# A change to a kernel

A Trainium2 kernel in raw Bass. Each change is traced through the code before it is run; then its result is given, and at the end why.

## The inputs

From the reference program:

~~~python
kernel_name = 'mk_adaln_d2_jaxref_r8_7bc368'
~~~

The reference program's inputs, by name, type and shape:

~~~text
L0_attn_hidden_states: float32 [1, 2048, 128]
L0_attn_q_w: float32 [1024, 128]
L0_attn_k_w: float32 [256, 128]
L0_attn_v_w: float32 [256, 128]
L0_attn_o_w: float32 [128, 1024]
L0_attn_dw_r: float32 [128, 1, 7]
L0_attn_pw_r: float32 [128, 128]
L0_attn_dw_i: float32 [128, 1, 7]
L0_attn_pw_i: float32 [128, 128]
L0_attn_gate_w: float32 [128, 128]
L0_attn_alpha_raw: float32 [1]
L0_ffn_w1_w: float32 [512, 128]
L0_ffn_w1_s: float32 [512]
L0_ffn_w2_w: float32 [512, 128]
L0_ffn_w2_s: float32 [512]
L0_ffn_h1_w: float32 [512, 512]
L0_ffn_h1_s: float32 [512]
L0_ffn_h2_w: float32 [512, 512]
L0_ffn_h2_s: float32 [512]
L0_ffn_w3_w: float32 [128, 512]
L0_ffn_w3_s: float32 [128]
L0_c: float32 [1, 128]
L0_wmod: float32 [128, 768]
L1_attn_qkv_w: float32 [384, 128]
L1_attn_qkv_b: float32 [384]
L1_attn_fc_w: float32 [128, 128]
L1_attn_fc_b: float32 [128]
L1_ffn_rw1: float32 [128, 512]
L1_ffn_rb1: float32 [512]
L1_ffn_rw2: float32 [512, 8]
L1_ffn_rb2: float32 [8]
L1_ffn_W1: float32 [8, 128, 512]
L1_ffn_b1: float32 [8, 512]
L1_ffn_W2: float32 [8, 512, 128]
L1_ffn_b2: float32 [8, 128]
L1_c: float32 [1, 128]
L1_wmod: float32 [128, 768]
~~~

## The kernel

This version passes the check below. Parts that the changes do not touch are left out, as marked.

~~~python
from collections import namedtuple
from contextlib import ExitStack
import numpy as np
import concourse.bass as bass
from concourse import mybir
F32 = mybir.dt.float32
F32R = mybir.dt.float32r
BF16 = mybir.dt.bfloat16
I32 = mybir.dt.int32
ALU = mybir.AluOpType
ACT = mybir.ActivationFunctionType
AX = mybir.AxisListType.X
P = 128
TOK = 2048
NT = TOK // P
TB = TOK // 512
# ... lines 17 to 23 left out
FF = 512
FB = FF // P
# ... lines 26 to 32 left out
CONSTS = [("ident", 128), ("before", 64), ("ones", 128), ("lo_q", 1), ("lo_k", 1), ("one_rows", 1)]
MODS = [("c", 2), ("wmod0", 768), ("wmod1", 768), ("dft", 4 * M), ("idft", 128), ("mask_row", 128),
        ("mask_col", 512)]
SPECTRAL = [("qw", 1024), ("kw", 256), ("vw", 256), ("ow", 1024), ("dw_r", KS), ("dw_i", KS), ("pw_r", 128),
            ("pw_i", 128), ("gate_w", 128), ("alpha", 1)]
FFN = [("w1", 512), ("w2", 512), ("h1", 2048), ("h2", 2048), ("w3", 512), ("s1", 4), ("s2", 4), ("hs1", 4),
# ... lines 39 to 41 left out
MOE = [("rw1", 512), ("rb1", 4), ("rw2", 32), ("rb2", 8), ("ew1", EXP * FF), ("eb1", EXP * FB),
       ("ew2", EXP * FF), ("eb2", 128)]
ROUTER = [("rw1", 512), ("rb1", 4), ("rw2", 32), ("rb2", 8), ("eb2", 128), ("eb1", EXP * FB)]
# ... lines 45 to 49 left out
SEMS = """x_in consts_in mods_in spectral_in ffn_in attn_in moe_in sigmoids silu_ready mod_ready vec stats ln_var ln_std
ln_z zT_ready hT_ready hT_first hT_second w_first w_second weight_split af_ready ah_ready bh_ready hb_free diag_ready tables bcast_ready bcast_copied dft_ready spec_copied dc_ready qkv_ready q_copied
kv_copied g_ready conv_step gelu_ready pw_ready pw_step y_ready
mask_ready s_ready s_max s_neg s_exp s_rcp p_ready pT_ready pT_copied o_ready o_copied aT_ready low_step
yT_ready yT_copied idft_ready x1_ready u_ready t_ready ug_ready a_ready h_ready b_ready w3_ready w3_scaled
# ... lines 55 to 61 left out
def adaln_pair(nc, x_in, consts_in, mods_in, spectral_in, ffn_in, attn_in, moe_in, out):
    with ExitStack() as ctx:
        def sb(name, shape, dt=F32, where=ctx, side=None):
            return where.enter_context(nc.sbuf_tensor(name, shape, dt, side=side))
        sem = namedtuple("Semaphores", SEMS)(*[ctx.enter_context(nc.semaphore(n)) for n in SEMS])
        ps = ctx.enter_context(nc.psum_tensor("ps", [P, 8, 512], F32))
# ... lines 68 to 71 left out
        CW = sb("CW", [P, width(CONSTS)])
# ... lines 73 to 92 left out
        gb = sb("gb", [P, 5, P])
        hcol = sb("hcol", [P, 2])
        fcg = sb("fcg", [P, P])
        hs = sb("hs", [P, FB])
        ss = sb("ss", [P, FB])
# ... lines 98 to 111 left out
        with l0:
            FW = sb("FW", [P, width(FFN)], where=l0)
            spectral = ExitStack()
            with spectral:
                DW = sb("DW", [P, width(MODS)], where=spectral)
                SW = sb("SW", [P, width(SPECTRAL)], where=spectral)
# ... lines 118 to 137 left out
            w1_ = [sb(f"w1_{i}", [P, 2, FF], F32R, where=l0, side="right") for i in range(2)]
            h1_ = [sb(f"h1_{i}", [P, FB * FF], F32R, where=l0, side="right") for i in range(2)]
            h2_ = [sb(f"h2_{i}", [P, FB * FF], F32R, where=l0) for i in range(2)]
            tanh_t = sb("tanh_t", [P, 2, 512], where=l0)
            ug = sb("ug", [P, 2, 512], where=l0)
            af = sb("af", [P, 2, 512], where=l0)
            bf = sb("bf", [P, 2, 512], where=l0)
            act_a = [sb(f"act_a{i}", [P, FB, 512], F32R, where=l0) for i in range(2)]
            act_b = [sb(f"act_b{i}", [P, FB, 512], F32R, where=l0) for i in range(2)]
            act_c = sb("act_c", [P, FB, 512], where=l0)
# ... lines 148 to 151 left out
        rw1_ = [sb(f"rw1_{i}", [P, FF], F32R, side="right") for i in range(2)]
        OnT = sb("OnT", [P, 2, 512], side="right")
        zx = sb("zx", [P, NT, 2, ROW], side="right")
        rh = sb("rh", [P, 2, FB, 512], side="right")
# ... lines 156 to 179 left out
        with l2:
# ... lines 181 to 199 left out
            w = sb("w", [P, 5, 2, FF], where=l2)
            own_expert = sb("own_expert", [P, TILES, EXP], where=l2)
            b1_parts = sb("b1_parts", [P, TILES, FB, EXP], where=l2)
            b1 = sb("b1", [P, TILES, FB], where=l2)
            w1h = sb("w1h", [P, 2, FF], F32R, where=l2)
            w1l = sb("w1l", [P, 2, FF], F32R, where=l2)
# ... lines 206 to 210 left out
            eh = sb("eh", [P, 2, FB, SLOTS], where=l2)
# ... lines 212 to 220 left out
        cw, dw_, sw, fw, aw, mw = (columns(t, p) for t, p in ((CW, CONSTS), (DW, MODS), (SW, SPECTRAL), (FW, FFN),
# ... lines 222 to 229 left out
        def cols(i, size):
            return slice(i * size, (i + 1) * size) if isinstance(i, int) else bass.ts(i, size)
        def due(count):
            return not isinstance(count, int) or count > 0
# ... lines 234 to 237 left out
        turns = [("nat", k, pair) for k in range(19) for pair in range(2)] + [("rows", 0)] \
            + [("nat", k, pair) for k in range(19, LEAD) for pair in range(2)]
        for s in range(256):
# ... lines 241 to 246 left out
            if s % 16 == rows_kt and s < 240:
                turns.append(("rows", s // 16 + 1))
        turns.append(("turn", 16))
        turn_at = {t: i for i, t in enumerate(turns)}
# ... lines 251 to 253 left out
        w_in = (sem.w_in0, sem.w_in1, sem.w_in2, sem.w_in3, sem.w_in4)
        read_in = (sem.read_in0, sem.read_in1, sem.read_in2, sem.read_in3, sem.read_in4)
        added = (sem.added0, sem.added1)
        tiles_read = [(TILES + 4 - n) // 5 for n in range(5)]
        row_at, choice_at, tile_at, limit_at, base_at, lower_at = 0, 32, 34, 57, 65, 73
        w1_at = width(MOE[:4])
# ... lines 260 to 266 stand in the diff
            at = turn_at[what]
            return 2 * (at % 2) if at <= last_nat else at % 2
        first_turn, last_turn = turn_bank("turn", 15), turn_bank("turn", 16)
        z_bank, rh_bank = (2, 3, 2, 3), (4, 5, 7, 6)
        reads = [sum(t[0] != "rows" for t in turns[:i + 1]) for i in range(len(turns))]
        def turn_read(*what):
            return reads[turn_at[what]]
        def wait_turn(engine, *what):
            at = turn_at[what]
            behind = at - 2 if at <= last_nat else at - 1
            if behind >= 0:
# ... lines 278 to 284 stand in the diff
        items = [("stack", n) for n in range(20)] + [("value", u) for u in range(NT // 2)] \
            + [("stack", n) for n in range(20, len(stacks))]
        item_at = {item: i for i, item in enumerate(items)}
        def between(part_):
            total = len(items) - early
            return items[early + total * part_ // (2 * LEAD):early + total * (part_ + 1) // (2 * LEAD)]
        def item_bank(*what):
            return 4 + item_at[what] % 4
        def wait_item_bank(engine, *what):
            if item_at[what] >= 4:
                kind, n = items[item_at[what] - 4]
                if kind == "value":
                    engine.wait_ge(sem.v_copied, n + 1)
                elif n < early:
# ... lines 299 to 305 stand in the diff
            at = norm_no(k, t) - 1
            return sum(b - a + 1 for _, a, b in norms[:at]) + 2 + t - norms[at][1]
        groups = [(ri, j) for ri in range(2) for j in range(KV)]
        low_bank = (0, 1, 4, 5)
        mod_cols = modv[:, :].rearrange("p (k three) -> p k three", three=3)
        shift, gate_raw = mod_cols[:, :, 0], mod_cols[:, :, 2]
        block_ = ctx.enter_context(nc.Block())
        @block_.sync
        def _(sp):
# ... lines 315 to 318 left out
            sp.dma_start(FW[:, :], ffn_in).then_inc(sem.ffn_in, 16)
# ... lines 320 to 322 left out
            sp.dma_start(MW[:, w1_at + P:w1_at + P + EXP * FB], moe_in[:, b1_at:b1_at + EXP * FB]).then_inc(sem.moe_in, 16)
# ... lines 324 to 335 left out
            def expert_weights(i):
# ... lines 337 to 339 left out
                sp.dma_start(w[:, i % 5, :, :], experts[:, :, bass.ds(e * FF, FF)]).then_inc(w_in[i % 5], 16)
# ... lines 341 to 365 left out
        def _(pool):
# ... lines 367 to 381 left out
            pool.wait_ge(sem.vec, 19)
            pool.tensor_scalar(diag[:, 2, :], ident, gv[:, 2:3], None, ALU.mult).then_inc(sem.diag_ready, 1)
            pool.tensor_tensor(hcol[:, 0:1], gv[:, 2:3], cv[:, 2:3], ALU.mult).then_inc(sem.vec, 1)
            pool.tensor_tensor(hcol[:, 1:2], gv[:, 2:3], modv[:, 6:7], ALU.mult).then_inc(sem.vec, 1)
            pool.wait_ge(sem.vec, 21)
            pool.tensor_scalar(diag[:, 3, :], ident, hcol[:, 0:1], None, ALU.mult).then_inc(sem.diag_ready, 1)
# ... lines 388 to 399 stand in the diff
                pool.tensor_copy(Qb[:, hg, :], Qs[:, hg, cols(qb, 512)]).then_inc(sem.q_filled, 1)
            def split_max(grp):
                at = 3 * grp
                pool.wait_ge(sem.m_top, grp + 1)
                if grp:
                    pool.wait_ge(sem.bank_ready, turn_at["rows", grp - 1] + 1)
# ... lines 406 to 409 left out
                pool.tensor_tensor(m2[:, :, 4:8], m2[:, :, 0:4], mhi[:, :].bitcast(F32).rearrange("p (q g) -> p q g", g=G4),
                                   ALU.subtract).then_inc(sem.m_step, 1)
            def stack(n):
                kq, hg, tb = stacks[n]
                pool.wait_ge(sem.kq_hi, n + 1)
                pool.wait_ge(sem.kq_full, n + 1 - early)
                pool.tensor_tensor((Ks, Qs)[kq][:, hg, tb * 512:tb * 512 + 512], full[:, n % 4, :], hi[:, n % 4, :].bitcast(F32),
                                   ALU.subtract).then_inc(sem.kq_done, 1)
# ... lines 418 to 424 left out
            pool.wait_ge(sem.kq_done, early)
# ... lines 426 to 431 left out
            pool.wait_ge(sem.kq_done, len(stacks))
            pool.wait_ge(sem.bcast_copied, 2)
            pool.tensor_tensor(fcg[:, :], aw["fc"], gb[:, 2, :], ALU.mult).then_inc(sem.gains_made, 1)
            pool.wait_ge(sem.ln_z, rows_made(2, 15))
            pool.wait_ge(sem.zT_ready, TB * 2)
            for b in range(TB):
                part_z, xt = z[:, 4 * b:4 * b + 4, :], x[:, 4 * b:4 * b + 4, :]
                pool.tensor_tensor(part_z, part_z, wide(gb[:, 3, :], [P, 4, P], 1), ALU.mult).then_inc(sem.z_scaled, 1)
                pool.tensor_tensor(xt, xt, wide(gb[:, 4, :], [P, 4, P], 1), ALU.add).then_inc(sem.z_scaled, 1)
# ... lines 441 to 443 left out
                split_max(grp)
                if grp <= 12:
                    fill((grp - 1) // 4 + 1, (grp - 1) % 4)
            pool.wait_ge(sem.index_real, 1)
            for c in range(2):
                pool.tensor_copy(zx[:, :, c, P], index_f[:, row_at + NT * c:row_at + NT * c + NT]).then_inc(sem.row_made, 1)
# ... lines 450 to 456 stand in the diff
                pool.wait_ge(sem.hT_first, TB + b + 1)
                block = slice(512 * b, 512 * b + 512)
                pool.tensor_tensor(hT1[1][:, block], hT[:, block], hT1[0][:, block].bitcast(F32), ALU.subtract) \
                    .then_inc(sem.hT_second, 1)
            pool.wait_ge(sem.row_made, 4)
            pool.wait_ge(sem.buf_zero, 16 * 11)
# ... lines 463 to 476 left out
        def _(act):
# ... lines 478 to 483 left out
            def ln_std(k, t=0):
                no = norm_no(k, t)
                mine = slice(*norms[no - 1][1:])
                act.wait_ge(sem.ln_var, no)
                act.activation(sd[:, mine], ve[:, mine], ACT.Sqrt).then_inc(sem.ln_std, 1)
            def ln_out(k, b):
                act.wait_ge(sem.zT_ready, TB * (k - 1) + b + 1)
                at = turned_bank(k, b)
                act.activation(hT[:, 512 * b:512 * b + 512], bank(at), ACT.Identity,
                               bias=modv[:, 3 * k:3 * k + 1], scale=cv[:, k:k + 1]).then_inc(sem.hT_ready, 1)
                if k != 2:
                    first = (hT0 if k == 1 else hT1)[0]
                    act.activation(first[:, 512 * b:512 * b + 512], bank(at), ACT.Identity,
                                   bias=modv[:, 3 * k:3 * k + 1], scale=cv[:, k:k + 1]) \
                       .then_inc(sem.hT_first, 1)
            ln_std(0)
# ... lines 500 to 508 left out
            for n in range(4):
                act.wait_ge(sem.qkv_ready, n + 1)
                act.activation(QT[:, 2 * n:2 * n + 2, :], bank(4 + n).rearrange("p (b n) -> p b n", b=2),
                               ACT.Copy).then_inc(sem.q_copied, 1)
            act.wait_ge(sem.qkv_ready, 5)
            act.wait_ge(sem.zero_set, 2)
            for half in range(2):
                rows = slice(64 * half, 64 * half + 64)
                act.activation(Kp[rows, :, half::2, :],
                               ps[rows, 0, :].rearrange("p (j r n) -> p r j n", j=2, r=2), ACT.Copy) \
                   .then_inc(sem.kv_copied, 1)
            act.wait_ge(sem.qkv_ready, 6)
            act.activation(Vl[:, :, :], bank(1).rearrange("p (r n) -> p r n", r=2), ACT.Copy) \
# ... lines 522 to 534 left out
            for i, (ri, j) in enumerate(groups):
                act.wait_ge(sem.pT_ready, i + 1)
                act.activation(PT[:, i % 2, :], bank(2 + i % 2), ACT.Copy).then_inc(sem.pT_copied, 1)
# ... lines 538 to 540 left out
                rows = slice(64 * (j % 2), 64 * (j % 2) + 64)
                act.activation(OT[rows, 4 * (j // 2):4 * (j // 2) + 4, ri, :],
                               ps[rows, 2 + i % 2, :].rearrange("p (b n) -> p b n", b=4), ACT.Copy) \
                   .then_inc(sem.o_copied, 1)
            for ri in range(2):
                act.wait_ge(sem.conv_step, 2 * KS - 1 + ri)
                act.activation(cacc[:, ri, :, :], cacc[:, ri, :, :], ACT.Gelu).then_inc(sem.gelu_ready, 1)
            for b in range(4):
                act.wait_ge(sem.yT_ready, b + 1)
# ... lines 550 to 561 stand in the diff
                for fb in range(FB):
                    act.wait_ge(sem.u_ready, 4 * tb + fb + 1)
                    act.activation(tanh_t[:, fb % 2, :], bank(fb % 2), ACT.Tanh, scale=hs[:, fb:fb + 1]) \
# ... lines 565 to 573 stand in the diff
                    if due(4 * tb + ob - 1):
                        act.wait_ge(sem.b_ready, 4 * tb + ob - 1)
                    act.activation(bf[:, ob % 2, :], bank(4 + ob % 2), ACT.Gelu, scale=fw["hs1"][:, ob:ob + 1]) \
                       .then_inc(sem.hb_free, 1)
            def ffn_c(tb, then=None):
                for ob in range(FB):
                    if ob == 2 and then:
                        then()
                    act.wait_ge(sem.h_ready, 8 * tb + 4 + ob + 1)
# ... lines 583 to 598 stand in the diff
                ffn_c(tb)
            ffn_b(TB - 1)
            ffn_c(TB - 1, lambda: ln_std(2))
            act.activation(idle_s[:, 2:3], cw["ones"][:, 0:1], ACT.Sqrt).then_inc(sem.tables, 1)
            for b in range(3):
                ln_out(2, b)
            ln_std(2, 12)
            act.wait_ge(sem.attn_in, 16)
            def stack(n):
                kq, hg, tb = stacks[n]
# ... lines 609 to 613 left out
                if n >= early:
                    act.activation(full[:, n % 4, :], bank(item_bank("stack", n)), ACT.Identity,
                                   bias=(kb_one, aw["qb1"])[kq][:, hg:hg + 1]).then_inc(sem.kq_full, 1)
            def value_tiles(u):
# ... lines 618 to 620 left out
                act.activation(V[:, 2 * u:2 * u + 2, :].rearrange("p t (h w) -> p t h w", w=VW)[:, :, :, 0:D1],
                               bank(item_bank("value", u)).rearrange("p (t h w) -> p t h w", t=2, w=VW)[:, :, :, 0:D1],
                               ACT.Copy).then_inc(sem.v_copied, 1)
            def copy_max_rows(grp):
                act.wait_ge(sem.bank_ready, turn_at["rows", grp] + 1)
                if due(grp):
                    act.wait_ge(sem.mrow_in, 32 * grp)
                act.activation(mT[:, :], ps[0:8, turn_bank("rows", grp), :], ACT.Copy).then_inc(sem.rows_read, 1)
            def exps(s):
                if s % 16 == (rows_kt + 1) % 16 and 0 < s < 240:
                    copy_max_rows(s // 16 + 1)
                for g in range(G4):
                    if s % 16 == 2 and g == 0 and s > 16:
                        act.wait_ge(sem.pv_ready, 16 * (s // 16))
                        act.activation(U[:, :], bank(6), ACT.Copy).then_inc(sem.u_copied, 1)
                    n = 4 * s + g
                    if g == 0:
                        if due(s - 3):
                            act.wait_ge(sem.pv_ready, s - 3)
# ... lines 640 to 649 stand in the diff
                for kind, n in between(part_):
                    (stack if kind == "stack" else value_tiles)(n)
                if part_ == 37:
                    copy_max_rows(0)
            for s in range(256):
                if s == 2:
                    act.wait_ge(sem.kq_done, len(stacks))
                exps(s)
            act.wait_ge(sem.pv_ready, 256)
            act.activation(U[:, :], bank(6), ACT.Copy).then_inc(sem.u_copied, 1)
            def modulated(b):
                act.wait_ge(sem.zT_ready, TB * 2 + b + 1)
                block = slice(512 * b, 512 * b + 512)
                act.activation(hT1[0][:, block], bank(z_bank[b]), ACT.Identity, bias=modv[:, 9:10], scale=cv[:, 3:4]) \
                   .then_inc(sem.hT_first, 1)
                act.activation(hT[:, block], bank(z_bank[b]), ACT.Identity, bias=modv[:, 9:10], scale=cv[:, 3:4]) \
                   .then_inc(sem.hT_ready, 1)
# ... lines 667 to 672 left out
            ln_std(3)
# ... lines 674 to 677 left out
            ln_std(3, 12)
# ... lines 679 to 682 left out
            for tb in range(1, TB):
                for fb in range(FB):
# ... lines 685 to 695 left out
            def hidden(i):
# ... lines 697 to 700 left out
                for fb in range(FB):
# ... lines 702 to 715 left out
            for tb in range(TB):
# ... lines 717 to 719 left out
                act.activation(gtT[:, tb % 2, :], ps[0:8, 6 + tb % 2, :], ACT.Copy).then_inc(sem.gtT_copied, 1)
# ... lines 721 to 726 left out
        def _(pe):
# ... lines 728 to 781 left out
            for i, (ri, j) in enumerate(groups):
# ... lines 783 to 801 left out
            for ri in range(2):
                pe.wait_ge(sem.gelu_ready, ri + 1)
                for half in range(2):
                    n = 2 * ri + half
                    pe.matmul(ps[:, 4 + n, 0:16 * NH_], sw[("pw_r", "pw_i")[ri]],
                              cacc[:, ri, 16 * half:16 * half + 16, :].rearrange("p c f -> p (c f)"),
# ... lines 808 to 820 left out
            def unread(to, count):
                for _ in range(count):
                    pe.matmul(bank(to), ident, aw["kw1"], start=True, stop=True)
            unread(1, 4)
            def z_transposes(k, b):
                pe.wait_ge(sem.ln_z, rows_made(k, 4 * b + 3))
# ... lines 827 to 834 stand in the diff
            def three(to, w, v, start, stop):
                pe.matmul(to, w[0], v[0], start=start, stop=False)
                pe.matmul(to, w[0], v[1], start=False, stop=False)
                return pe.matmul(to, w[1], v[0], start=False, stop=stop)
            def both(parts, *where):
                return [p[where] for p in parts]
            every = slice(None)
            def ffn_up(tb):
                v = both(hT0, every, cols(tb, 512))
                for fb in range(FB):
                    if due(4 * tb + fb - 1):
                        pe.wait_ge(sem.af_ready, 4 * tb + fb - 1)
# ... lines 847 to 855 stand in the diff
                        if ob == 0:
                            pe.wait_ge(ready, 4 * tb + fb + 1)
                        col = fb * FF + ob * P
                        last = three(bank(4 + ob % 2), both(w, every, slice(col, col + P)),
                                     both(src, every, fb), fb == 0, fb == FB - 1)
                    last.then_inc(sem.h_ready, 1)
            def ffn_down(tb):
# ... lines 863 to 865 left out
                for qt in range(4):
                    for fb in range(FB):
                        last = pe.matmul(ps[:, 6, qt * P:qt * P + P], act_c[:, fb, qt * P:qt * P + P],
                                         fw["w3"][:, fb * P:fb * P + P], start=(fb == 0), stop=(fb == FB - 1))
                last.then_inc(sem.w3_ready, 1)
            pe.wait_ge(sem.hT_second, 1)
            pe.wait_ge(sem.w_second, 3)
            ffn_up(0)
            pe.wait_ge(sem.diag_ready, 4)
# ... lines 875 to 889 stand in the diff
                ffn_down(tb - 1)
                ffn_up(tb + 1)
                ffn_hidden(tb, 1)
            ffn_hidden(TB - 1, 0)
            ffn_down(TB - 2)
            ffn_hidden(TB - 1, 1)
            ffn_down(TB - 1)
            for b in range(3):
                z_transposes(2, b)
            def stack(n):
                kq, hg, tb = stacks[n]
# ... lines 901 to 910 left out
            def nat(k, pair):
# ... lines 912 to 918 left out
                for g in (2 * pair, 2 * pair + 1):
                    rows = slice(32 * g, 32 * g + 32)
                    last = pe.matmul(bank(turn_bank("nat", k, pair) + g % 2), Qb[rows, hg, qt * P:qt * P + P],
                                     Ks[rows, hg, c * 512:c * 512 + 512], start=True, stop=True)
                last.then_inc(sem.bank_ready, 1)
            def max_rows(grp):
                pe.wait_ge(sem.m_step, 3 * (grp + 1))
                wait_turn(pe, "rows", grp)
                for qt in range(4):
                    last = pe.transpose(ps[0:8, turn_bank("rows", grp), qt * P:qt * P + P], m2[:, qt, :], ident)
# ... lines 929 to 935 left out
            def values(s, half):
                hg, kt = s // 16 % 4, s % 16
                if kt == 0 and half == 0:
                    if due(s // 16):
                        pe.wait_ge(sem.u_copied, s // 16)
                queries = slice(256 * half, 256 * half + 256)
                for g in range(G4):
                    if half == 0:
                        pe.wait_ge(sem.exp_done, 4 * s + g + 1)
                    col = (4 * hg + g) * VW
                    last = pe.matmul(ps[32 * g:32 * g + VW, 6, queries], V[:, kt, col:col + VW],
                                     probs[:, 4 * ((s + 2) % 4) + g, queries], start=(kt == 0 and half == 0),
                                     stop=(kt == 15 and half == 1), skip_group_check=True)
                if half:
# ... lines 950 to 954 left out
            def keep_warm():
                for g in (2, 3):
                    rows = slice(32 * g, 32 * g + 32)
                    pe.matmul(bank(g), Ks[rows, 0, 0:P], Ks[rows, 0, 0:512], start=True, stop=True)
# ... lines 959 to 986 left out
            def step(s):
# ... lines 988 to 990 left out
                def scores(g):
# ... lines 992 to 994 left out
                    rows = slice(32 * g, 32 * g + 32)
                    pe.matmul(score(n), Ks[rows, hg, kt * P:kt * P + P], Qb[rows, hg, :],
# ... lines 997 to 1014 left out
                    values(s - 2, 1)
                if kt == turn_kt and s > 16:
                    turn_outputs(s // 16)
                if kt == rows_kt and s < 240:
                    max_rows(s // 16 + 1)
# ... lines 1020 to 1028 stand in the diff
            pe.wait_ge(sem.kq_done, early)
            for k in range(LEAD):
                for half in range(2):
                    nat(k, half)
                    for kind, n in between(2 * k + half):
                        (stack if kind == "stack" else value_tiles)(n)
                if k == 18:
                    max_rows(0)
            pe.wait_ge(sem.kq_full, len(stacks) - 3 - early)
            unread(item_bank("stack", len(stacks) - 4), 3)
            pe.wait_ge(sem.kq_full, len(stacks) - early)
# ... lines 1040 to 1045 left out
            for s in (254, 255):
                for half in range(2):
                    values(s, half)
            pe.wait_ge(sem.aux_ready, 3)
            turn_outputs(16)
            def turn_z(b):
                pe.wait_ge(sem.ln_z, rows_made(3, 4 * b + 3))
                if b > 1:
                    pe.wait_ge(sem.hT_ready, TB * 2 + b - 1)
                for i in range(4):
# ... lines 1056 to 1062 stand in the diff
                        pe.wait_ge(sem.rh_copied, 4 * tb + fb - 3)
                    three(bank(rh_bank[fb]), both(rw1_, every, slice(fb * P, fb * P + P)), both(hT1, every, cols(tb, 512)),
                          True, True).then_inc(sem.rh_ready, 1)
            def router_scores(tb):
                pe.wait_ge(sem.rh_copied, 4 * tb + 4)
                pe.wait_ge(sem.aux_ready, 4)
                if tb > 1:
                    pe.wait_ge(sem.sc_read, tb - 1)
                for qt in range(4):
                    for fb in range(FB):
                        last = pe.matmul(ps[:, tb % 2, qt * EXP:qt * EXP + EXP], rh[:, tb % 2, fb, qt * P:qt * P + P],
                                         mw["rw2"][:, fb * EXP:fb * EXP + EXP], start=(fb == 0), stop=(fb == FB - 1))
                last.then_inc(sem.sc_ready, 1)
            def places(tb):
                pe.wait_ge(sem.moe_consts, 1)
                pe.wait_ge(sem.index_real, 1)
                if tb < 2:
# ... lines 1080 to 1086 stand in the diff
                          start=True, stop=False, skip_group_check=True)
                for q in range(3):
                    pe.matmul(to[:, q + 1:4, :], cw["ones"], wide(picks[:, 4 * tb + q, :], [P, 3 - q, EXP], 1),
                              start=False, stop=False, skip_group_check=True)
                for b in range(tb):
                    pe.matmul(to, cw["ones"], wide(part[:, b, :], [P, 4, EXP], 1), start=False, stop=False, skip_group_check=True)
# ... lines 1093 to 1137 left out
            unread(1, 8)
# ... lines 1139 to 1145 left out
            def up(i):
                pe.wait_ge(sem.w1_lo, i + 1)
                pe.wait_ge(sem.gl_ready, i + 1)
                for fb in range(FB):
                    if i:
                        pe.wait_ge(sem.eh_copied, 4 * (i - 1) + fb + 1)
                    at = slice(fb * P, fb * P + P)
                    three(up_bank(fb)[:, 0:SLOTS], (w1h[:, i % 2, at], w1l[:, i % 2, at]), (ghh[:, i % 2, :], ghl[:, i % 2, :]), True, True) \
                        .then_inc(sem.eh_ready, 1)
            def down(i):
# ... lines 1156 to 1159 left out
                for q in range(2):
                    for fb in range(FB):
                        last = pe.matmul(ps[:, 2 + i % 2, q * P:q * P + P], eh[:, i % 2, fb, q * P:q * P + P],
                                         w[:, i % 5, 1, fb * P:fb * P + P], start=(fb == 0), stop=(fb == FB - 1))
# ... lines 1164 to 1183 left out
        def _(dve):
# ... lines 1185 to 1190 left out
            def variance(k, t=0):
                no = norm_no(k, t)
                first, last = norms[no - 1][1:]
                dve.wait_ge(sem.stats, 32 * k + 2 * last)
                dve.tensor_scalar(ve[:, first:last], mv[:, first:last, 1], 1e-5, None, ALU.add).then_inc(sem.ln_var, 1)
            def inverse(k, t=0):
                no = norm_no(k, t)
                mine = slice(*norms[no - 1][1:])
                dve.wait_ge(sem.ln_std, no)
                dve.reciprocal(rstd[:, mine], sd[:, mine]).then_inc(sem.ln_z, 1)
                dve.wait_ge(sem.ln_z, rows_made(k, norms[no - 1][1]) - 1)
            def normal(k, first, last):
                for t in range(first, last):
                    to = z[:, t, :] if k < 3 else zx[:, t, 0, 0:P]
                    dve.tensor_scalar(to, x[:, t, :], mv[:, t, 0:1], rstd[:, t:t + 1],
                                      ALU.subtract, ALU.mult).then_inc(sem.ln_z, 1)
            def ln(k):
                variance(k)
                inverse(k)
                normal(k, 0, NT)
# ... lines 1211 to 1239 left out
            dve.tensor_tensor(alx[:, :], gv[:, 0:1], alg[:, :], ALU.subtract).then_inc(sem.vec, 1)
# ... lines 1241 to 1289 left out
            dve.wait_ge(sem.ffn_in, 16)
            for i in range(2):
                dve.tensor_copy(w1_[0][:, i, :], fw[("w1", "w2")[i]]).then_inc(sem.w_first, 1)
                dve.wait_ge(sem.w_first, i + 1)
                dve.tensor_tensor(w1_[1][:, i, :], fw[("w1", "w2")[i]], w1_[0][:, i, :].bitcast(F32),
                                  ALU.subtract).then_inc(sem.w_second, 1)
            dve.tensor_copy(h1_[0][:, :], fw["h1"]).then_inc(sem.w_first, 1)
            dve.wait_ge(sem.w_first, 3)
            dve.tensor_tensor(h1_[1][:, :], fw["h1"], h1_[0][:, :].bitcast(F32), ALU.subtract) \
# ... lines 1299 to 1309 left out
            for n in range(4):
                ri, c = n // 2, slice(16 * (n % 2), 16 * (n % 2) + 16)
# ... lines 1312 to 1322 left out
            dve.wait_ge(sem.ffn_in, 16)
            dve.wait_ge(sem.attn_in, 16)
            dve.wait_ge(sem.consts_in, 16)
            dve.tensor_tensor(w3g[:, :], fw["s3"], gv[:, 1:2], ALU.mult).then_inc(sem.vec, 1)
# ... lines 1327 to 1331 left out
            dve.tensor_scalar(hs[:, :], fw["s1"], 0.5, None, ALU.mult).then_inc(sem.vec, 1)
            dve.wait_ge(sem.vec, 14)
            dve.tensor_tensor(ss[:, :], hs[:, :], fw["s2"], ALU.mult).then_inc(sem.vec, 1)
# ... lines 1335 to 1341 left out
            dve.tensor_tensor(fcbg[:, :], fcb_all[:, :], gv[:, 2:3], ALU.mult).then_inc(sem.vec, 1)
            dve.wait_ge(sem.vec, 19)
            def add_spectral(b):
                dve.wait_ge(sem.idft_ready, b + 1)
                xt = x[:, 4 * b:4 * b + 4, :]
                dve.tensor_tensor(xt, tiles4(bank((5 + b) % 8)), xt, ALU.add).then_inc(sem.x1_ready, 1)
# ... lines 1348 to 1357 stand in the diff
                dve.tensor_tensor(hT0[1][:, block], hT[:, block], hT0[0][:, block].bitcast(F32),
# ... lines 1359 to 1373 stand in the diff
                    dve.tensor_tensor(act_a[1][:, fb, :], af[:, fb % 2, :], act_a[0][:, fb, :].bitcast(F32),
                                      ALU.subtract).then_inc(sem.a_ready, 1)
                for fb in range(FB):
                    n = 4 * tb + fb + 1
                    dve.wait_ge(sem.t_ready, n)
                    dve.scalar_tensor_tensor(out=ug[:, fb % 2, :], in0=tanh_t[:, fb % 2, :], scalar=1.0,
                                             in1=bank(fb % 2), op0=ALU.add, op1=ALU.mult).then_inc(sem.ug_ready, 1)
                    dve.wait_ge(sem.ug_ready, n)
                    if due(n - 2):
                        dve.wait_ge(sem.a_ready, n - 2)
# ... lines 1384 to 1394 stand in the diff
            def ffn_out(tb):
                dve.wait_ge(sem.w3_ready, tb + 1)
                if due(tb):
                    dve.wait_ge(sem.x2_ready, tb)
                dve.tensor_tensor(w3t[:, :, :], tiles4(bank(6)), wide(gb[:, 0, :], [P, 4, P], 1),
                                  ALU.mult).then_inc(sem.w3_scaled, 1)
                dve.wait_ge(sem.w3_scaled, tb + 1)
# ... lines 1402 to 1412 stand in the diff
            with dve.Fori(1, TB - 1) as tb:
                ffn_b(tb)
                ffn_out(tb - 1)
                ffn_gates(tb + 1)
            ffn_b(TB - 1)
            ffn_out(TB - 2)
# ... lines 1419 to 1421 left out
            variance(2)
            inverse(2)
            normal(2, 0, 12)
# ... lines 1425 to 1427 left out
            variance(2, 12)
            inverse(2, 12)
            normal(2, 12, NT)
# ... lines 1431 to 1462 left out
            for n in range(early):
                kq, hg, tb = stacks[n]
                dve.wait_ge(sem.kq_ready, n + 1)
                dve.wait_ge(sem.kq_hi, n + 1)
                if kq:
                    dve.scalar_tensor_tensor(out=Qb[:, hg, :], in0=bank(item_bank("stack", n)), scalar=aw["qb1"][:, hg:hg + 1],
                                             in1=hi[:, n % 4, :].bitcast(F32), op0=ALU.add, op1=ALU.subtract).then_inc(sem.first_filled, 1)
                dve.scalar_tensor_tensor(out=(Ks, Qs)[kq][:, hg, tb * 512:tb * 512 + 512], in0=bank(item_bank("stack", n)),
                                         scalar=(kb_one, aw["qb1"])[kq][:, hg:hg + 1], in1=hi[:, n % 4, :].bitcast(F32),
                                         op0=ALU.add, op1=ALU.subtract).then_inc(sem.kq_done, 1)
# ... lines 1473 to 1477 left out
            dve.wait_ge(sem.kq_full, len(stacks) - early)
# ... lines 1479 to 1484 left out
            dve.tensor_tensor(eb2g[:, :], mw["eb2"][0:EXP, :], gb[0:EXP, 1, :], ALU.mult).then_inc(sem.moe_consts, 1)
# ... lines 1486 to 1540 left out
            variance(3)
            normalise(16)
            inverse(3)
            normal(3, 0, 4)
            turned(3)
            normal(3, 4, 8)
            residual(3)
            variance(3, 12)
            normal(3, 8, 12)
            inverse(3, 12)
            normal(3, 12, 16)
# ... lines 1552 to 1563 left out
                              cw["before"].rearrange("p (e j) -> p e j", e=EXP), ALU.mult).then_inc(sem.tab_step, 1)
# ... lines 1565 to 1579 left out
            dve.tensor_tensor(first_f[:, :], numbers, first_f[:, :], ALU.subtract).then_inc(sem.tab_step, 1)
# ... lines 1581 to 1586 left out
            def weights(i):
# ... lines 1588 to 1592 left out
                dve.tensor_tensor(w1l[:, i % 2, :], w[:, i % 5, 0, :], w1h[:, i % 2, :].bitcast(F32), ALU.subtract) \
                   .then_inc(sem.w1_lo, 1)
            def second_rows(i):
# ... lines 1596 to 1599 left out
                dve.tensor_tensor(ghl[:, i % 2, :], gh[:, i % 2, :], ghh[:, i % 2, :].bitcast(F32), ALU.subtract) \
                   .then_inc(sem.gl_ready, 1)
            def b1_table():
# ... lines 1603 to 1606 left out
                dve.tensor_tensor(b1_parts[:, :, :, :], wide(own_expert[:, :, :], [P, TILES, FB, EXP], 2),
                                  wide(mw["eb1"].rearrange("p (e f) -> p f e", f=FB), [P, TILES, FB, EXP], 1), ALU.mult).then_inc(sem.b1_step, 1)
                dve.wait_ge(sem.b1_step, 2)
                dve.tensor_reduce(b1[:, :, :], b1_parts[:, :, :, :], AX, ALU.add).then_inc(sem.b1_step, 1)
            def gates(part_):
                if part_ == 0:
                    dve.tensor_reduce(top[:, :], sc[:, :, :], AX, ALU.max).then_inc(sem.gate_step, 1)
                    dve.wait_ge(sem.gate_step, 1)
                    dve.tensor_tensor(sc[:, :, :], sc[:, :, :], wide(top[:, :], [P, NT, EXP], 2), ALU.subtract).then_inc(sem.gate_step, 1)
# ... lines 1616 to 1637 left out
            for i in range(TILES):
# ... lines 1639 to 1645 left out
                dve.tensor_tensor(ye[:, i % 2, :, :], ps[:, 2 + i % 2, 0:SLOTS].rearrange("p (q d) -> p q d", q=2),
                                  wide(gb[:, 1, :], [P, 2, P], 1), ALU.mult).then_inc(sem.scaled, 1)
# ... lines 1648 to 1663 left out
def _pack(pack, parts):
    cols = []
    for name, n in pack:
        a = np.asarray(parts[name], np.float32)
# ... lines 1668 to 1686 left out
        "before": np.tile(np.tril(np.ones((EXP, EXP)), -1).reshape(1, -1), (P, 1)),
# ... lines 1688 to 1699 left out
def kernel(**inputs):
# ... lines 1701 to 1714 left out
    ffn = {
        "w1": i["L0_ffn_w1_w"].T, "w2": i["L0_ffn_w2_w"].T, "h1": _blocks(i["L0_ffn_h1_w"].T),
        "h2": _blocks(i["L0_ffn_h2_w"].T), "w3": _blocks(i["L0_ffn_w3_w"].T), "s1": _columns(i["L0_ffn_w1_s"]),
# ... lines 1718 to 1733 left out
    moe = {
# ... lines 1735 to 1737 left out
        "ew2": _blocks(i["L1_ffn_W2"].reshape(EXP * FF, P)), "eb2": i["L1_ffn_b2"],
    }
    arrays = {
        "x_in": np.ascontiguousarray(i["L0_attn_hidden_states"].reshape(TOK, P)),
        "consts_in": _pack(CONSTS, consts), "mods_in": _pack(MODS, mods), "spectral_in": _pack(SPECTRAL, spectral),
        "ffn_in": _pack(FFN, ffn), "attn_in": _pack(ATTN, attn), "moe_in": _pack(MOE, moe),
# ... lines 1744 to 1751 left out
~~~

## The check

Each version is built for the chip and then run in the instruction-level simulator with its race detector on. The run must end, and the outputs must be finite and agree with the reference within bounds. A version can fail by a data race, a semaphore race, a deadlock, NaN or inf, wrong values, a read of memory that it has not written, or a refusal by the build. The simulator fills memory that was never written with NaN and refuses most reads of bytes that still belong to an earlier tile.

## Change 1, to the kernel above

~~~diff
--- before.py
+++ after.py
@@ -260,7 +260,7 @@
         b1_at, w2_at, b2_at = width(MOE[:5]), width(MOE[:6]), width(MOE[:7])
         experts = moe_in[:, w1_at:w1_at + 2 * (w2_at - w1_at)].rearrange("p (k c) -> p k c", k=2)
         def turned_bank(k, b):
-            return ((1, 4, 7, 6), (1, 2, 3, 0))[k - 1][b]
+            return ((1, 2, 6, 7), (1, 2, 3, 0))[k - 1][b]
         def up_bank(fb):
             return bank((0, 1, 4, 5)[fb])
         def turn_bank(*what):
@@ -278,7 +278,7 @@
                 engine.wait_ge(sem.bank_read, reads[behind])
                 if turns[behind][0] == "rows":
                     engine.wait_ge(sem.rows_read, turns[behind][1] + 1)
-        stacks = [(0, 0, tb) for tb in range(TB)] + [(1, 0, 0)] + [(0, 1, tb) for tb in range(TB)] \
+        stacks = [(0, 0, tb) for tb in range(TB - 1)] + [(1, 0, 0), (0, 0, TB - 1)] + [(0, 1, tb) for tb in range(TB)] \
             + [(1, hg, 0) for hg in range(1, HG)] + [(0, hg, tb) for hg in range(2, HG) for tb in range(TB)] \
             + [(1, hg, tb) for hg in range(HG) for tb in range(1, TB)]
         early = 5
@@ -299,7 +299,7 @@
                     engine.wait_ge(sem.kq_done, n + 1)
                 else:
                     engine.wait_ge(sem.kq_full, n + 1 - early)
-        norms = [(k, a, b) for k, parts in enumerate((((0, 16),), ((0, 4), (4, 8), (8, 12), (12, 16)), ((0, 12), (12, 16)), ((0, 12), (12, 16)))) for a, b in parts]
+        norms = [(k, a, b) for k, parts in enumerate((((0, 16),), ((0, 4), (4, 16)), ((0, 12), (12, 16)), ((0, 12), (12, 16)))) for a, b in parts]
         def norm_no(k, t):
             return 1 + [m == k and a <= t < b for m, a, b in norms].index(True)
         def rows_made(k, t):
@@ -388,12 +388,20 @@
             pool.tensor_tensor(hcol[:, 1:2], hcol[:, 1:2], fcbg[:, 0:1], ALU.add).then_inc(sem.vec, 1)
             pool.wait_ge(sem.vec, 22)
             pool.tensor_scalar(diag[:, 4, :], ident, hcol[:, 1:2], None, ALU.mult).then_inc(sem.diag_ready, 1)
-            pool.wait_ge(sem.hT_second, 2)
-            pool.wait_ge(sem.ffn_in, 16)
-            pool.tensor_copy(h2_[0][:, :], fw["h2"]).then_inc(sem.weight_split, 1)
+            def second_part(n):
+                pool.wait_ge(sem.ah_ready, n + 1)
+                fb = n % FB
+                pool.tensor_tensor(act_a[1][:, fb, :], af[:, fb % 2, :], act_a[0][:, fb, :].bitcast(F32),
+                                   ALU.subtract).then_inc(sem.a_ready, 1)
+            for n in range(FB):
+                second_part(n)
             pool.wait_ge(sem.weight_split, 1)
-            pool.tensor_tensor(h2_[1][:, :], fw["h2"], h2_[0][:, :].bitcast(F32), ALU.subtract) \
-                .then_inc(sem.weight_split, 1)
+            for fb in range(FB):
+                part_h = slice(fb * FF, fb * FF + FF)
+                pool.tensor_tensor(h2_[1][:, part_h], fw["h2"][:, part_h], h2_[0][:, part_h].bitcast(F32), ALU.subtract) \
+                    .then_inc(sem.weight_split, 1)
+            for n in range(FB, 2 * FB):
+                second_part(n)
             def fill(qb, hg):
                 if not (isinstance(qb, int) and qb == 0):
                     pool.wait_ge(sem.st_ready, 64 * (4 * (qb - 1) + hg + 1))
@@ -450,7 +458,7 @@
                 pool.memset(zx[:, :, c, P + 1:ROW], 0.0).then_inc(sem.row_made, 1)
             pool.wait_ge(sem.moe_in, 48)
             pool.tensor_copy(rw1_[0][:, :], mw["rw1"]).then_inc(sem.weight_split, 1)
-            pool.wait_ge(sem.weight_split, 3)
+            pool.wait_ge(sem.weight_split, 6)
             pool.tensor_tensor(rw1_[1][:, :], mw["rw1"], rw1_[0][:, :].bitcast(F32), ALU.subtract).then_inc(sem.weight_split, 1)
             for b in range(TB):
                 pool.wait_ge(sem.hT_ready, TB * 2 + b + 1)
@@ -550,12 +558,10 @@
                 act.activation(YT[:, 4 * b:4 * b + 4, :], tiles4(bank(1 + b)), ACT.Copy).then_inc(sem.yT_copied, 1)
             act.activation(idle_s[:, 0:1], cw["ones"][:, 0:1], ACT.Sqrt).then_inc(sem.tables, 1)
             ln_std(1)
-            ln_std(1, 4)
             ln_out(1, 0)
-            ln_out(1, 1)
             act.activation(idle_s[:, 1:2], cw["ones"][:, 0:1], ACT.Tanh).then_inc(sem.tables, 1)
             act.wait_ge(sem.vec, 19)
-            def ffn_gates(tb):
+            def ffn_gates(tb, then=None):
                 def first_part(fb):
                     act.wait_ge(sem.af_ready, 4 * tb + fb + 1)
                     act.activation(act_a[0][:, fb, :], af[:, fb % 2, :], ACT.Copy).then_inc(sem.ah_ready, 1)
@@ -565,9 +571,19 @@
                        .then_inc(sem.t_ready, 1)
                     if fb:
                         first_part(fb - 1)
+                if then:
+                    then()
                 first_part(FB - 1)
-            def ffn_b(tb):
+            def gains():
+                act.wait_ge(sem.bcast_ready, 5)
+                act.activation(gb[:, 0:4, :], ps[:, 7, :].rearrange("p (n d) -> p n d", n=4), ACT.Copy).then_inc(sem.bcast_copied, 1)
+                act.activation(gb[:, 4, :], ps[:, 6, 0:P], ACT.Copy).then_inc(sem.bcast_copied, 1)
+            def split_h2():
+                act.activation(h2_[0][:, :], fw["h2"], ACT.Copy).then_inc(sem.weight_split, 1)
+            def ffn_b(tb, then=None):
                 for ob in range(FB):
+                    if ob and then:
+                        then[ob - 1]()
                     act.wait_ge(sem.h_ready, 8 * tb + ob + 1)
                     act.activation(act_b[0][:, ob, :], bank(4 + ob % 2), ACT.Gelu, scale=fw["hs1"][:, ob:ob + 1]) \
                        .then_inc(sem.bh_ready, 1)
@@ -583,16 +599,10 @@
                     act.activation(act_c[:, ob, :], bank(4 + ob % 2), ACT.Gelu, scale=fw["hs2"][:, ob:ob + 1]) \
                        .then_inc(sem.hb_free, 1)
             ffn_gates(0)
-            act.wait_ge(sem.bcast_ready, 5)
-            act.activation(gb[:, 0:4, :], ps[:, 7, :].rearrange("p (n d) -> p n d", n=4), ACT.Copy).then_inc(sem.bcast_copied, 1)
-            act.activation(gb[:, 4, :], ps[:, 6, 0:P], ACT.Copy).then_inc(sem.bcast_copied, 1)
-            ffn_b(0)
-            ln_std(1, 8)
-            ln_std(1, 12)
-            ffn_gates(1)
-            ffn_c(0)
-            ln_out(1, 2)
-            ln_out(1, 3)
+            ln_std(1, 4)
+            ffn_b(0, (gains, lambda: ln_out(1, 1), split_h2))
+            ffn_gates(1, lambda: ln_out(1, 2))
+            ffn_c(0, lambda: ln_out(1, 3))
             with act.Fori(1, TB - 1) as tb:
                 ffn_b(tb)
                 ffn_gates(tb + 1)
@@ -640,10 +650,10 @@
                     act.wait_ge(sem.st_ready, n + 1)
                     act.activation(probs[:, 4 * ((s + 2) % 4) + g, :], score(n), ACT.Exp, scale=SCALE1) \
                        .then_inc(sem.exp_done, 1)
-            for n in range(3):
+            for n in range(4):
                 stack(n)
             ln_out(2, 3)
-            for n in range(3, early):
+            for n in range(4, early):
                 stack(n)
             act.activation(idle_s[:, 3:4], cw["ones"][:, 0:1], ACT.Exp).then_inc(sem.tables, 1)
             for part_ in range(2 * LEAD):
@@ -827,8 +837,7 @@
                 for i in range(4):
                     last = pe.transpose(ps[:, turned_bank(k, b), i * P:i * P + P], z[:, 4 * b + i, :], ident)
                 last.then_inc(sem.zT_ready, 1)
-            for b in range(2):
-                z_transposes(1, b)
+            z_transposes(1, 0)
             pe.wait_ge(sem.x1_ready, TB)
             unread(5, 2)
             pe.wait_ge(sem.ffn_in, 16)
@@ -847,9 +856,11 @@
                     three(bank(fb % 2), both(w1_, every, 0, slice(fb * P, fb * P + P)), v, True, True)
                     three(bank(2 + fb % 2), both(w1_, every, 1, slice(fb * P, fb * P + P)), v, True, True) \
                         .then_inc(sem.u_ready, 1)
-            def ffn_hidden(tb, half):
+            def ffn_hidden(tb, half, then=None):
                 src, w, ready = ((act_a, h1_, sem.a_ready), (act_b, h2_, sem.b_ready))[half]
                 for ob in range(FB):
+                    if ob == 2 and then:
+                        then()
                     if due(8 * tb + 4 * half + ob - 1):
                         pe.wait_ge(sem.hb_free, 8 * tb + 4 * half + ob - 1)
                     for fb in range(FB):
@@ -875,15 +886,14 @@
             for n in range(5):
                 pe.matmul(ps[:, 7 - n // 4, n % 4 * P:n % 4 * P + P], cw["ones"], diag[:, n, :], start=True, stop=True) \
                   .then_inc(sem.bcast_ready, 1)
-            pe.wait_ge(sem.hT_ready, 2)
-            ffn_hidden(0, 0)
-            pe.wait_ge(sem.hT_second, 2)
-            ffn_up(1)
-            pe.wait_ge(sem.weight_split, 2)
-            ffn_hidden(0, 1)
+            ffn_hidden(0, 0, lambda: z_transposes(1, 1))
             pe.wait_ge(sem.bcast_copied, 2)
             z_transposes(1, 2)
             z_transposes(1, 3)
+            pe.wait_ge(sem.hT_second, 2)
+            ffn_up(1)
+            pe.wait_ge(sem.weight_split, 5)
+            ffn_hidden(0, 1)
             pe.wait_ge(sem.hT_second, TB)
             with pe.Fori(1, TB - 1) as tb:
                 ffn_hidden(tb, 0)
@@ -1020,9 +1030,10 @@
             for n in range(early):
                 if n == 2:
                     pe.wait_ge(sem.w3_scaled, TB)
-                if n == 3:
+                if n == 4:
+                    unread(0, 1)
                     z_transposes(2, 3)
-                pe.wait_ge(sem.hT_ready, TB + 1 + (n if n < TB else 0))
+                pe.wait_ge(sem.hT_ready, TB + 1 + stacks[n][2])
                 stack(n)
             pe.wait_ge(sem.hT_ready, TB * 2)
             unread(0, 3)
@@ -1056,7 +1067,7 @@
                     last = pe.transpose(ps[:, z_bank[b], i * P:i * P + P], zx[:, 4 * b + i, 0, 0:P], ident)
                 last.then_inc(sem.zT_ready, 1)
             def router(tb):
-                pe.wait_ge(sem.weight_split, 4)
+                pe.wait_ge(sem.weight_split, 7)
                 pe.wait_ge(sem.hT_second, TB + tb + 1)
                 for fb in range(FB):
                     if tb:
@@ -1080,7 +1091,6 @@
                     pe.wait_ge(sem.hT_ready, TB * 2 + tb + 3)
                 else:
                     pe.wait_ge(sem.placed, tb - 1)
-                    unread(2 + tb % 2, 2)
                 pe.wait_ge(sem.picked, tb + 1)
                 to = ps[:, 2 + tb % 2, 0:4 * EXP].rearrange("p (q e) -> p q e", e=EXP)
                 pe.matmul(to, cw["ones"][0:1, :], wide(index_f[0:1, base_at:base_at + EXP], [1, 4, EXP], 1),
@@ -1348,10 +1358,6 @@
             def statistics(b):
                 dve.wait_ge(sem.x1_ready, b + 1)
                 ln_stats(1, b)
-                variance(1, 4 * b)
-            def rows(b):
-                inverse(1, 4 * b)
-                normal(1, 4 * b, 4 * b + 4)
             def second_parts(b):
                 block = slice(512 * b, 512 * b + 512)
                 dve.wait_ge(sem.hT_first, b + 1)
@@ -1359,15 +1365,17 @@
                                   ALU.subtract).then_inc(sem.hT_second, 1)
             add_spectral(0)
             statistics(0)
+            variance(1)
             add_spectral(1)
-            statistics(1)
-            rows(0)
+            inverse(1)
+            normal(1, 0, 4)
             add_spectral(2)
             add_spectral(3)
-            rows(1)
+            statistics(1)
             second_parts(0)
-            second_parts(1)
             statistics(2)
+            statistics(3)
+            variance(1, 4)
             def ffn_gates(tb):
                 def second_part(fb):
                     dve.wait_ge(sem.ah_ready, 4 * tb + fb + 1)
@@ -1384,11 +1392,14 @@
                     dve.scalar_tensor_tensor(out=af[:, fb % 2, :], in0=ug[:, fb % 2, :], scalar=ss[:, fb:fb + 1],
                                              in1=bank(2 + fb % 2), op0=ALU.mult, op1=ALU.mult) \
                        .then_inc(sem.af_ready, 1)
-                    if fb:
+                    if fb and not (isinstance(tb, int) and tb < 2):
                         second_part(fb - 1)
-                second_part(FB - 1)
-            def ffn_b(tb):
+                if not (isinstance(tb, int) and tb < 2):
+                    second_part(FB - 1)
+            def ffn_b(tb, then=None):
                 for ob in range(FB):
+                    if ob and then:
+                        then[ob - 1]()
                     dve.wait_ge(sem.hb_free, 8 * tb + ob + 1)
                     dve.tensor_tensor(act_b[1][:, ob, :], bf[:, ob % 2, :], act_b[0][:, ob, :].bitcast(F32),
                                       ALU.subtract).then_inc(sem.b_ready, 1)
@@ -1402,11 +1413,10 @@
                 xt = x[:, cols(tb, 4), :]
                 dve.tensor_tensor(xt, xt, w3t[:, :, :], ALU.add).then_inc(sem.x2_ready, 1)
             ffn_gates(0)
-            statistics(3)
-            ffn_b(0)
+            inverse(1, 4)
+            normal(1, 4, 8)
+            ffn_b(0, (lambda: normal(1, 8, 12), lambda: normal(1, 12, 16), lambda: second_parts(1)))
             ffn_gates(1)
-            rows(2)
-            rows(3)
             second_parts(2)
             second_parts(3)
             dve.wait_ge(sem.bcast_copied, 2)
~~~

### Trace

1. Hunks in order.
   - `turned_bank(1, b)` goes from banks 1,4,7,6 to 1,2,6,7.
   - `stacks` swaps entries 3 and 4.
   - `norms` for k=1 becomes (0,4),(4,16).
   - Pool makes `act_a[1]` for tb 0 and 1, and h2's second part in four pieces. `weight_split` constants become 6, 5 and 7.
   - ACT takes `gains`, `split_h2` and `ln_out(1,1..3)` inside the ffn functions. It runs stack 3 before `ln_out(2,3)`.
   - PE moves the transposes for blocks 1, 2 and 3, and the early stack waits change. One `unread(0, 1)` is added and one unread in `places` is removed.
   - DVE reorders statistics, norms and `second_parts`, and skips `second_part` for integer tb < 2.

2. Norm numbers. Part sizes are 17, 5, 13, and so on. `rows_made(1,3)` = 17+2+3 = 22, made by 17, one reciprocal and four rows. `rows_made(1,7)` = 22+2+3 = 27, (1,11) = 31, (1,15) = 35. `inverse(1,4)` waits for `rows_made(1,4)-1` = 23, exactly after its own reciprocal. `variance(1)` needs stats 32+8 = 40 after `statistics(0)`. `variance(1,4)` needs 64, and all four statistics precede it. `ln_std(1,4)` waits `ln_var` 3, and DVE issues that variance before `ffn_gates(0)`. Later k values go through the same formulas, so they shift together.

3. Could the first part stall? DVE does `normal(1,0,4)`, PE's `z_transposes(1,0)` follows at 22, and ACT's `ln_out(1,0)` gives `hT_first` 1. DVE's `second_parts(0)` then gives `hT_second` 1, which PE awaits before `ffn_up(0)`. `add_spectral(2)` and `(3)` come before it on DVE and need only idft. PE's `x1_ready` 4 is met. No cycle.

4. Pool's `second_part(n)`. DVE writes `af` slot fb%2 after `wait_ge(sem.a_ready, n - 2)`, which covers Pool's read of the previous occupant. Pool itself waited `ah_ready`, so ACT's read is covered too. DVE no longer waits on `ah_ready` between `ug` writes; is the reuse of `ug` still ordered? The `ug` write n waits `t_ready` n. Before tanh n (1-based), ACT ran `first_part`, which waited `af_ready` n-2. That is the completion of the last reader of the slot. The same wait covers `tanh_t`. At the turn to tb=1, tanh 5 follows `first_part(3)` (`af_ready` 4) and tanh 6 needs only 4. Ordered.

5. `a_ready` has two producers: Pool gives 1 to 8, DVE 9 to 16. In the DVE loop tb is a register, so the isinstance test is false and DVE does the parts for blocks 2 and 3. At n=10 it waits `a_ready` 8 before its first `second_part`, so increment 9 cannot come before Pool's 8. Waits of 1 to 8 are met by Pool alone. Overwriting `act_a[1]` for tb=1 needs `ah_ready` 5, hence `u_ready` 5, which PE posts after all of `ffn_hidden(0,0)`. The Trainium skill's page on TensorE says matmuls complete in program order, so those reads are done.

6. PE inside `ffn_hidden(0,0)`: ob=0 waits `a_ready` 1 to 4, so `af_ready` is 4 and bank 2's last DVE read is finished. At ob=2 `z_transposes(1,1)` writes bank 2 and needs `ln_z` 27. DVE gives that from `normal(1,4,8)` straight after `ffn_gates(0)`, with `ln_std` 3 from ACT after its own gates. Neither needs PE's ob 2. `ffn_up(1)` rewrites bank 2 after `hT_second` 2, which follows `hT_first` 2, the second of ACT's two reads.

7. The interleaving in `ffn_b(0)`. ACT: ob 0 gives `hb_free` 1; gains needs `bcast_ready` 5, issued before `ffn_hidden(0,0)`; ob 1 gives `hb_free` 2; `ln_out(1,1)` needs `zT_ready` 2; ob 2 needs `h_ready` 3 and `b_ready` 1; `split_h2`; ob 3 needs `h_ready` 4 and `b_ready` 2. PE ob 2 and 3 need `hb_free` 1 and 2. DVE: ob 0; `normal(1,8,12)`; ob 1 at `hb_free` 2; `normal(1,12,16)`; ob 2 at 3; `second_parts(1)` at `hT_first` 2; ob 3 at 4. Every wait points backwards.

8. Banks 6 and 7. The broadcasts write 7 and 6 after `x1_ready` 4, so the idft reads are over. PE waits `bcast_copied` 2 before `z_transposes(1,2)` (bank 6, `ln_z` 31) and `(1,3)` (bank 7, 35). `ffn_down(0)` writes bank 6 inside the loop, after `wait_ge(sem.hT_second, TB)`, which follows both reads by ACT. Bank 4 no longer holds a transpose. Its last reader is the YT copy, which the idft and x1 follow, so dropping `wait_ge(sem.hT_ready, 2)` loses nothing.

9. `ffn_gates(1)`. Does Pool hold it up for ever? DVE at n=7 needs `a_ready` 5. Pool reaches that after `weight_split` 1, posted by ACT before its ob 3 and so before ACT's `ffn_gates(1)`. The four subtractions wait on nothing more. ACT's `ln_out(1,2)` needs `zT_ready` 3, issued before `ffn_up(1)`. `ffn_hidden(0,1)` ob 2 needs `hb_free` 5 from `ffn_c(0)` ob 0; `ln_out(1,3)` then needs `zT_ready` 4. `second_parts(2)` and `(3)` need `hT_first` 3 and 4. PE then passes `hT_second` 4. No cycle.

10. `weight_split`: ACT 1, Pool 2 to 5, the `rw1_` copy 6, its remainder 7. Waits of 1, 5, 6 and 7 fit, and each later increment is behind a wait for the earlier ones. Is h2_ free of spectral data when ACT writes it? That write follows `h_ready` 3, after `x1_ready` 4 and the whole spectral chain. ACT reads `fw["h2"]` after `vec` 19 was waited, with DVE having waited `ffn_in`. Widths: 4 times 512 equals FB*FF = 2048. The operands are SBUF only, and Copy into F32R is already the form of `act_a[0]`.

11. Early stacks: n=3 is (1,0,0) and n=4 is (0,0,3). The wait `TB + 1 + stacks[n][2]` gives 5, 6, 7, 5, 8. n=3 uses bank 7 and hi slot 3; n=4 uses bank 4 and slot 0. PE issues `z_transposes(2,3)` before waiting for 8, and ACT runs stacks 0 to 3 and then `ln_out(2,3)`. DVE's `normal(2,12,16)` comes before its early loop. DVE tests `kq`, so `Qb` is filled at n=3. All five are done before `nat`, since PE waits `kq_done` 5. ACT's inner waits in stack are left out.

12. `unread(0, 1)` writes bank 0. Its last readers (tanh and `ug` of tb 3) are covered by `a_ready` 16, waited in `ffn_hidden(3,0)`, and the transposes follow on the same queue. The unread removed from `places` posted nothing; the group there still opens with `start=True`, behind `placed`.

13. Weighing. No fault was found. The riskiest new access is the transpose into bank 2 during `ffn_hidden(0,0)`; the four `a_ready` waits at ob 0 close it. Next is the shared `a_ready`, closed by DVE's wait for 8. What remains is the left-out lines in stack and `nat`, which may depend on stack order. The forecast is a pass.

Verdict before the run: it passes the check (chance of passing: 88 in 100).

### Result

The version passed the check.

## Why change 1 passed

A near version failed with a data race:

~~~text
PsumBankConflict: PSUM bank conflict (core 0): Activation READ(ps) and the earlier PE WRITE(ps) both use PSUM bank 7, partitions 0-31, and nothing orders them: the earlier instruction is PE instruction #742 and engine Activation is only synchronized with PE instructions through #741.
Prior Instruction I-5563 :  PE Matmult out=[dt.float32@ps_set+3584:[[4096, 128], [1, 512]]] in=[dt.float32@AW_set:[[1673, 128], [1, 512]], dt.float32@CW_set:[[323, 128], [1, 128]]] start_tensor_calc=True stop_tensor_calc=True tile_size=(128, 128) tile_position=(0, 0) 
[cut]
~~~

From that version to this one:

~~~diff
--- before.py
+++ after.py
@@ -1032,5 +1032,5 @@
                     pe.wait_ge(sem.w3_scaled, TB)
                 if n == 4:
-                    unread(7, 1)
+                    unread(0, 1)
                     z_transposes(2, 3)
                 pe.wait_ge(sem.hT_ready, TB + 1 + stacks[n][2])
~~~

The easiest place to break is the added filler matmul in PE's early stack loop. `unread(to, count)` posts no semaphore, so its write to `bank(to)` is safe only if earlier readers are already waited for and later readers wait on something PE posts after it.

With `unread(0, 1)`, the earlier readers in bank 0 are `tanh` and `ug` of tb 3. They precede `a_ready` 16, which PE waited for in `ffn_hidden(TB - 1, 0)`. The next writer is `z_transposes(2, 3)`, whose bank is also 0 (`turned_bank(2, 3)`). It is on the same queue and posts `zT_ready` 8 before `ln_out(2, 3)` reads.

The near version had `unread(7, 1)`. Stack 3, issued just before, lies in `item_bank` 4 + 3 = 7. Its readers need only its own post. The message shows PE #742 writing `ps_set+3584`, which is 7 * 512, from `AW_set` and `CW_set`. That matches `unread`'s `ident` and `aw["kw1"]`. Activation is synchronised only through #741, likely the last matmul of stack 3. The reader is likely ACT's read of stack 3; its lines are left out and the message does not print it.

The deciding rule comes from the message: two engines on one PSUM bank need an order. The PSUM page of the Trainium skill states the same per bank and quadrant.

On a chip. No chip run of this version is shown, and a pass in the simulator leaves that open.

The trace in hindsight. The forecast was right. Step 12 decided it: it names the last readers of bank 0 and the transposes that follow on the queue. It does not say why another bank would fail.

Step 10 is false where it says "each later increment is behind a wait for the earlier ones". Pool waits `weight_split` 1 and then posts 2 to 5 with no such wait between them. Increment 6, the `rw1_` copy, has none either; only 7 is behind the wait for 6. They hold because one engine, Pool, posts them all.

The other counts recompute correctly: 22, 27, 31, 35, waits 5, 6, 7, 5, 8, `a_ready` 8 at n=10. The result settles for the simulator the doubt over the left-out lines in `stack` and `nat`, on which steps 11 and 13 rested.

To carry over. When a matmul that posts no semaphore is added to a PE queue, check that the readers of its bank's previous contents are already waited for, and that a posting instruction follows before the next reader. A bank just posted to another engine fails this.
